# A change to a kernel

A Trainium2 kernel in raw Bass for eight cores. Each change is traced through the code before it is run; then its result is given, and at the end why.

## The inputs

From the reference program:

~~~python
kernel_name = 'mk_rec_standalone_d1_rec_r8_981db7'
_drawn_inputs = setup_inputs
def setup_inputs(seed: int=0):
    np.random.seed(seed)
    _w = jnp.asarray
    def _rec_inputs():
        import jax
        import jax.numpy as jnp
        _rk = jax.random.key(seed)
        r_query = -9.80646e-05 + 1.00041 * jax.random.normal(jax.random.fold_in(_rk, 1), (2048, 128), jnp.float32)
        r_keys = -9.97791e-05 + 0.999858 * jax.random.normal(jax.random.fold_in(_rk, 2), (2048, 200, 128), jnp.float32)
        r_mask = jax.random.randint(jax.random.fold_in(_rk, 3), (2048, 200), 0, 2, jnp.int32)
        return (r_query, r_keys, r_mask)
    r_query, r_keys, r_mask = _rec_inputs()
    def _L0_rec_setup():
        import jax, jax.numpy as jnp
        import numpy as np
        EMBED_DIM = 128
        HIDDEN_DIM = 64
        BATCH = 512
        SEQ_LEN = 200
        NEG_INF = -1000000000.0
        key = jax.random.key(seed)
        ks = jax.random.split(key, 9)
        d, h = (EMBED_DIM, HIDDEN_DIM)
        query = jax.random.normal(ks[0], (BATCH, d), dtype=jnp.float32)
        keys = jax.random.normal(ks[1], (BATCH, SEQ_LEN, d), dtype=jnp.float32)
        mask = jax.random.randint(ks[2], (BATCH, SEQ_LEN), 0, 2, dtype=jnp.int32)
        s1 = 1.0 / np.sqrt(4 * d)
        s2 = 1.0 / np.sqrt(h)
        W1 = jax.random.uniform(ks[3], (4 * d, h), jnp.float32, -s1, s1)
        b1 = jax.random.uniform(ks[4], (h,), jnp.float32, -s1, s1)
        W2 = jax.random.uniform(ks[5], (h, h), jnp.float32, -s2, s2)
        b2 = jax.random.uniform(ks[6], (h,), jnp.float32, -s2, s2)
        W3 = jax.random.uniform(ks[7], (h, 1), jnp.float32, -s2, s2)
        b3 = jax.random.uniform(ks[8], (1,), jnp.float32, -s2, s2)
        return {'query': query, 'keys': keys, 'mask': mask, 'W1': W1, 'b1': b1, 'W2': W2, 'b2': b2, 'W3': W3, 'b3': b3}
    _L0_rec_all = _L0_rec_setup()
    _L0_rec_in = {k: v for k, v in _L0_rec_all.items() if k in ('W1', 'b1', 'W2', 'b2', 'W3', 'b3')}
    del _L0_rec_all
    return {'r_query': r_query, 'r_keys': r_keys, 'r_mask': r_mask, 'L0_rec_W1': _L0_rec_in['W1'], 'L0_rec_b1': _L0_rec_in['b1'], 'L0_rec_W2': _L0_rec_in['W2'], 'L0_rec_b2': _L0_rec_in['b2'], 'L0_rec_W3': _L0_rec_in['W3'], 'L0_rec_b3': _L0_rec_in['b3']}
def setup_inputs(seed=0):
    import zlib
    import numpy as np
    out = dict(_drawn_inputs(seed))
    spreads = {}
    factors = {'L0_rec_b1': 8.0, 'L0_rec_b2': 2.989}
    for name, (base, spread) in spreads.items():
        noise = np.random.default_rng([zlib.crc32(name.encode()), seed]).standard_normal(out[name].shape)
        drawn = base * np.exp(spread * noise) if base else spread * noise
        out[name] = jnp.asarray(drawn.astype(out[name].dtype))
    for name, factor in factors.items():
        out[name] = (out[name] * factor).astype(out[name].dtype)
    return out
~~~

## The kernel

This version passes the check below.

~~~python
from contextlib import ExitStack
import numpy as np
import concourse.bass as bass
import concourse.mybir as mybir
from concourse.alu_op_type import AluOpType as ALU
F32 = mybir.dt.float32
BF16 = mybir.dt.bfloat16
I32 = mybir.dt.int32
ACT = mybir.ActivationFunctionType
AX = mybir.AxisListType
P = 128
NCORES = 8
NEG_INF = -1000000000.0
B, S, D, H = 2048 // NCORES, 200, 128, 64
CB = 16
NCH = B // CB
STEP = CB // 2
NSTEP = B // STEP
QT = 2 * S
RING = 7
MASK_AFTER = 5
PIECES = [(0, 0, 4), (0, 4, 8), (0, 8, 12), (0, 12, 16), (1, 0, 8), (1, 8, 16), (2, 0, 8), (2, 8, 16)]
PARTS = 3
QUADS, R4 = 4, 4
W1_AT, QT_AT, EARLY = 0, 4 * H, 4 * H + B
W2_AT = EARLY
W3_AT, B1_AT, B2_AT, B3_AT = (W2_AT + H + n for n in range(4))
SEL_AT = B3_AT + 1
NOT0_AT, IS2_AT = SEL_AT + R4, SEL_AT + R4 + 1
PARAMS = IS2_AT + 1
WE_ROWS = 88
WE_EARLY, WE_START = 32, 60
FILL_AFTER = (38, 50)
BURST = 2
BANKS = 4
JUNK = 4
WARM = 7
OUT_PARTS = 2
SOFTMAX_OPS = [[[0], [1], []], [[2], [3], [4]], [[5, 6], [], []]]
def l3_step(n):
    return 2 * n + 3
def broadcast_plan():
    units = [(n, u, q) for n in range(NCH) for u in range(2) for q in range(QUADS)]
    plan, place = [], 0
    while sum(map(len, plan)) < len(units):
        done = sum(map(len, plan))
        plan.append([k for k in range(done, min(done + BURST, len(units)))
                     if place >= 2 * l3_step(units[k][0]) + len(SOFTMAX_OPS) + (units[k][0] < NCH - 1)])
        place += 1
    return units, plan
UNITS, PLAN = broadcast_plan()
LAST_STEP = (len(PLAN) + 1) // 2
def units_at(t, place):
    return PLAN[2 * t + place] if 0 <= 2 * t + place < len(PLAN) else []
def row_of(k, j):
    _, u, q = UNITS[k]
    return STEP * (q // 2) + 4 * j + 2 * u + q % 2
HELPED = [110, 112, 114, 116, 118, 121, 123]
def helped_at(t, place):
    return [k for k in units_at(t, place) if k in HELPED]
def summed_through(k):
    return 2 * (k + 1 - sum(x <= k for x in HELPED))
def bank_plan():
    plan, last = {}, {bank: None for bank in range(BANKS)}
    def take(use):
        bank = next(iter(last))
        plan[use] = bank, last.pop(bank)
        last[bank] = use
    for t in range(LAST_STEP):
        if t == NSTEP + 1:
            last = {**{BANKS + j: None for j in range(2)}, **last}
        for n in range(NCH):
            if t == l3_step(n):
                take(("scores", n))
        for k in units_at(t, 0) + units_at(t, 1):
            take(("unit", k))
    return plan
BANK = bank_plan()
def build_program():
    nc = bass.Bass("TRN2", target_bir_lowering=False)
    keys = nc.dram_tensor("keys", (NCH, D, CB * S), F32, kind="ExternalInput").ap()
    params = nc.dram_tensor("params", (P, PARAMS), F32, kind="ExternalInput").ap()
    mask = nc.dram_tensor("mask", (QUADS * R4 * PARTS, NCH, S), I32, kind="ExternalInput").ap()
    out = nc.dram_tensor("out", (D, B), F32, kind="ExternalOutput").ap()
    with ExitStack() as ctx:
        def sb(name, shape, dt=F32):
            return ctx.enter_context(nc.sbuf_tensor(name, shape, dt))
        def ps(name):
            return ctx.enter_context(nc.psum_tensor(name, [P, 512], F32))
        def sem(name):
            return ctx.enter_context(nc.semaphore(name))
        ring = sb("ring", [P, RING, CB * S])
        we = sb("we", [P, B, H])
        par = sb("par", [P, PARAMS])
        mask_sb = sb("mask_sb", [P, NCH, S], I32)
        w_key = sb("w_key", [P, H])
        w_query = sb("w_query", [P, H])
        w3_sb = sb("w3_sb", [P, 2, 32])
        warm = sb("warm", [P, 512], BF16)
        sel = sb("sel", [P, R4, P], BF16)
        neg = sb("neg", [P, 1])
        bias1 = sb("bias1", [P, B // 2])
        h1 = sb("h1", [P, 2, 2, QT])
        h2 = sb("h2", [P, 2, 2, 2, QT])
        sc = sb("sc", [P, 2, S])
        pr = sb("pr", [P, 2, S])
        nmax = sb("nmax", [P, 2])
        rsum = sb("rsum", [P, 2])
        rinv = sb("rinv", [P, 2])
        high = sb("high", [P, S], BF16)
        rest = sb("rest", [P, S])
        middle = sb("middle", [P, S], BF16)
        parts = sb("parts", [P, 2, S], BF16)
        help_prob = [h1[:, x, 0, :] for x in range(2)]
        help_prod = [h1[:, x, 1, :] for x in range(2)]
        junk = sb("junk", [P, JUNK, S])
        out_t = sb("out_t", [P, B])
        w4 = par[:, W1_AT + 3 * H:W1_AT + 4 * H]
        q_t = par[:, QT_AT:QT_AT + B]
        w2 = par[:, W2_AT:W2_AT + H]
        ps_1 = [ps("ps_10"), ps("ps_11")]
        ps_2 = [ps("ps_20"), ps("ps_21")]
        ps_b = [ps(f"ps_b{i}") for i in range(BANKS)] + ps_1
        early_loaded = sem("early_loaded")
        params_loaded = sem("params_loaded")
        mask_loaded = sem("mask_loaded")
        first_keys = [sem(f"first_keys{i}") for i in range(len(PIECES))]
        keys_loaded = [sem(f"keys_loaded{i}") for i in range(RING)]
        w1_ready = sem("w1_ready")
        w1_copied = sem("w1_copied")
        qw_done = sem("qw_done")
        bias1_ready = sem("bias1_ready")
        cleared = sem("cleared")
        warm_ready = sem("warm_ready")
        mask_cleared = sem("mask_cleared")
        w3_ready = sem("w3_ready")
        sel_ready = sem("sel_ready")
        neg_ready = sem("neg_ready")
        filled = sem("filled")
        we_rows = sem("we_rows")
        we_slice = sem("we_slice")
        l1_done = sem("l1_done")
        relu1_done = sem("relu1_done")
        l2_done = sem("l2_done")
        relu2_done = sem("relu2_done")
        l3_done = sem("l3_done")
        masked = sem("masked")
        max_ready = sem("max_ready")
        exp_done = sem("exp_done")
        split = sem("split")
        parts_ready = sem("parts_ready")
        bc_done = sem("bc_done")
        rows_summed = sem("rows_summed")
        help_copied = sem("help_copied")
        help_product = sem("help_product")
        help_summed = sem("help_summed")
        stored = sem("stored")
        block = ctx.enter_context(nc.Block())
        @block.sync
        def _(sp):
            sp.dma_start(par[:, 0:EARLY], params[:, 0:EARLY]).then_inc(early_loaded, 16)
            for i, (n, i0, i1) in enumerate(PIECES):
                sp.dma_start(ring[:, n, i0 * S:i1 * S], keys[n][:, i0 * S:i1 * S]).then_inc(first_keys[i], 16)
                if i == MASK_AFTER:
                    sp.wait_ge(mask_cleared, 1)
                    for q in range(QUADS):
                        sp.dma_start(mask_sb[32 * q:32 * q + R4 * PARTS, :, :],
                                     mask[q * R4 * PARTS:(q + 1) * R4 * PARTS]).then_inc(mask_loaded, 16)
            for n in range(PIECES[-1][0] + 1, NCH):
                if n >= RING:
                    sp.wait_ge(rows_summed, CB * (n - RING + 1))
                sp.dma_start(ring[:, n % RING, :], keys[n]).then_inc(keys_loaded[n % RING], 16)
            for part in range(OUT_PARTS):
                rows = slice(part * B // OUT_PARTS, (part + 1) * B // OUT_PARTS)
                sp.wait_ge(rows_summed, summed_through(rows.stop // 2 - 1))
                if rows.stop == B:
                    sp.wait_ge(help_summed, 2 * len(HELPED))
                sp.dma_start(out[:, rows], out_t[:, rows]).then_inc(stored, 16)
            sp.wait_ge(stored, 16 * OUT_PARTS)
        @block.gpsimd
        def _(pool):
            nc.gpsimd.memset(w3_sb[:, :, :], 0.0).then_inc(cleared, 1)
            nc.gpsimd.memset(mask_sb[:, :, :], 0).then_inc(mask_cleared, 1)
            pool.wait_ge(params_loaded, 16)
            nc.gpsimd.tensor_copy(sel[:, :, :], par[:, SEL_AT:SEL_AT + R4].unsqueeze(2).to_broadcast([P, R4, P])
                                  ).then_inc(sel_ready, 1)
            nc.gpsimd.tensor_scalar(neg[:, :], par[:, B3_AT:B3_AT + 1], -1.0, NEG_INF, ALU.mult, ALU.add).then_inc(neg_ready, 1)
            def fill(n):
                if n == 0:
                    pool.wait_ge(neg_ready, 1)
                if n >= 2:
                    pool.wait_ge(exp_done, n - 1)
                nc.gpsimd.tensor_copy(sc[:, n % 2, :], neg[:, 0:1].to_broadcast([P, S])).then_inc(filled, 1)
            fill(0)
            fill(1)
            pool.wait_ge(w1_ready, 2)
            for h in range(H):
                if h in FILL_AFTER:
                    fill(2 + FILL_AFTER.index(h))
                ins = nc.gpsimd.tensor_scalar(we[:, WE_ROWS:, h], q_t[:, WE_ROWS:], w4[:, h:h + 1], w_key[:, h:h + 1],
                                              ALU.mult, ALU.add)
            ins.then_inc(we_slice, 1)
            for n in range(2 + len(FILL_AFTER), NCH):
                fill(n)
            for x, k in enumerate(HELPED):
                n = UNITS[k][0]
                pool.wait_ge(help_copied, x + 1)
                for j in range(2):
                    if x >= 2:
                        pool.wait_ge(help_summed, 2 * (x - 2) + j + 1)
                    i = row_of(k, j)
                    nc.gpsimd.tensor_tensor(help_prod[x % 2][:, j * S:(j + 1) * S], help_prob[x % 2][:, j * S:(j + 1) * S],
                                            ring[:, n % RING, i * S:(i + 1) * S], ALU.mult).then_inc(help_product, 1)
        @block.scalar
        def _(act):
            act.dma_start(par[:, EARLY:], params[:, EARLY:]).then_inc(params_loaded, 16)
            act.wait_ge(params_loaded, 16)
            act.wait_ge(qw_done, 1)
            nc.scalar.activation(bias1[:, :], ps_2[0][:, 0:B // 2], ACT.Identity,
                                 bias=par[:, B1_AT:B1_AT + 1]).then_inc(bias1_ready, 1)
            act.wait_ge(bias1_ready, 1)
            def relu1(t, j):
                k = 2 * t + j
                act.wait_ge(l1_done, k + 1)
                if t >= 2:
                    act.wait_ge(l2_done, 2 * (t - 1))
                for u in range(2):
                    ins = nc.scalar.activation(h1[:, t % 2, j, u * S:(u + 1) * S], ps_1[k % 2][:, u * S:(u + 1) * S],
                                               ACT.Relu, bias=bias1[:, 2 * k + u:2 * k + u + 1])
                ins.then_inc(relu1_done, 1)
            def relu2(t, half):
                n = t // 2
                act.wait_ge(l2_done, 2 * t + half + 1)
                if n >= 2:
                    act.wait_ge(l3_done, n - 1)
                nc.scalar.activation(h2[:, n % 2, t % 2, half, :], ps_2[half][:, 0:QT], ACT.Relu,
                                     bias=par[:, B2_AT:B2_AT + 1]).then_inc(relu2_done, 1)
            def exps(n):
                act.wait_ge(max_ready, n + 1)
                nc.scalar.activation(pr[:, n % 2, :], sc[:, n % 2, :], ACT.Exp, bias=nmax[:, n % 2:n % 2 + 1],
                                     accum_out=rsum[:, n % 2:n % 2 + 1]).then_inc(exp_done, 1)
            def help_copy(k):
                x = HELPED.index(k)
                act.wait_ge(bc_done, k + 1)
                if x >= 2:
                    act.wait_ge(help_product, 2 * (x - 1))
                nc.scalar.copy(help_prob[x % 2], ps_b[BANK["unit", k][0]][:, 0:QT]).then_inc(help_copied, 1)
            def help_sum(k):
                x = HELPED.index(k)
                for j in range(2):
                    act.wait_ge(help_product, 2 * x + j + 1)
                    r = CB * UNITS[k][0] + row_of(k, j)
                    product = help_prod[x % 2][:, j * S:(j + 1) * S]
                    nc.scalar.activation(product, product, ACT.Copy,
                                         accum_out=out_t[:, r:r + 1]).then_inc(help_summed, 1)
            for t in range(LAST_STEP + 1):
                if t < NSTEP:
                    relu1(t, 0)
                if t < NSTEP:
                    relu1(t, 1)
                for k in helped_at(t, 0):
                    help_copy(k)
                for n in range(NCH):
                    if t == l3_step(n):
                        exps(n)
                if 1 <= t <= NSTEP:
                    for half in range(2):
                        relu2(t - 1, half)
                for k in helped_at(t - 1, 1):
                    help_sum(k)
                for k in helped_at(t, 1):
                    help_copy(k)
                for k in helped_at(t, 0):
                    help_sum(k)
        @block.tensor
        def _(pe):
            pe.wait_ge(warm_ready, 1)
            for _ in range(WARM):
                pe.matmul(ps_b[0][:, :], warm[:, 0:P], warm[:, :], start=True, stop=True)
            pe.wait_ge(w1_ready, 2)
            for half in range(2):
                mm = pe.matmul(ps_2[0][half * H:(half + 1) * H, 0:B // 2], w_query[:, :], q_t[:, half:B:2],
                               start=True, stop=True)
            mm.then_inc(qw_done, 1)
            pe.wait_ge(params_loaded, 16)
            def layer1(t, j):
                k, n = 2 * t + j, t // 2
                i0 = 4 * k % CB
                if n <= PIECES[-1][0]:
                    for i, piece in enumerate(PIECES):
                        if piece[:2] == (n, i0):
                            pe.wait_ge(first_keys[i], 16)
                elif i0 == 0:
                    pe.wait_ge(keys_loaded[n % RING], 16 * (n // RING + (n % RING > PIECES[-1][0])))
                if 4 * k < WE_ROWS:
                    pe.wait_ge(we_rows, k + 1)
                elif 4 * k == WE_ROWS:
                    pe.wait_ge(we_slice, 1)
                if k >= 2:
                    pe.wait_ge(relu1_done, k - 1)
                for u in range(2):
                    for half in range(2):
                        r = 4 * k + 2 * u + half
                        i = r % CB
                        mm = pe.matmul(ps_1[k % 2][half * H:(half + 1) * H, u * S:(u + 1) * S], we[:, r, :],
                                       ring[:, n % RING, i * S:(i + 1) * S], start=True, stop=True)
                mm.then_inc(l1_done, 1)
            def layer2(t):
                pe.wait_ge(relu1_done, 2 * t + 2)
                for half in range(2):
                    if t >= 1:
                        pe.wait_ge(relu2_done, 2 * (t - 1) + half + 1)
                    for j in range(2):
                        mm = pe.matmul(ps_2[half][j * H:(j + 1) * H, 0:QT], w2[half * H:(half + 1) * H, :],
                                       h1[half * H:(half + 1) * H, t % 2, j, :], start=True, stop=True)
                    mm.then_inc(l2_done, 1)
            def free_bank(use, number):
                bank, former = BANK[use, number]
                if former and former[0] == "scores":
                    pe.wait_ge(masked, former[1] + 1)
                elif former and former[1] in HELPED:
                    pe.wait_ge(help_copied, HELPED.index(former[1]) + 1)
                elif former:
                    pe.wait_ge(rows_summed, summed_through(former[1]))
                return ps_b[bank]
            def layer3(n):
                pe.wait_ge(relu2_done, 4 * (n + 1))
                if n == 0:
                    pe.wait_ge(w3_ready, 1)
                bank = free_bank("scores", n)
                for u in range(2):
                    for q in range(QUADS):
                        mm = pe.matmul(bank[32 * q:32 * (q + 1), 0:S], w3_sb[:, u, :],
                                       h2[:, n % 2, q // 2, q % 2, u * S:(u + 1) * S], start=u == 0, stop=u == 1)
                mm.then_inc(l3_done, 1)
            def broadcast(units):
                for k in units:
                    if k == 0:
                        pe.wait_ge(sel_ready, 1)
                    pe.wait_ge(parts_ready, UNITS[k][0] + 1)
                    free_bank("unit", k)
                for j in range(2):
                    for k in units:
                        n, u, q = UNITS[k]
                        mm = pe.matmul(ps_b[BANK["unit", k][0]][:, j * S:(j + 1) * S],
                                       sel[32 * q:32 * (q + 1), 2 * u + j, :], parts[32 * q:32 * (q + 1), n % 2, :],
                                       start=True, stop=True)
                        if j == 1:
                            mm.then_inc(bc_done, 1)
            for t in range(LAST_STEP):
                if t < NSTEP:
                    layer1(t, 0)
                for n in range(NCH):
                    if t == l3_step(n):
                        layer3(n)
                if t < NSTEP:
                    layer1(t, 1)
                broadcast(units_at(t, 0))
                if 1 <= t <= NSTEP:
                    layer2(t - 1)
                broadcast(units_at(t, 1))
        @block.vector
        def _(dve):
            nc.vector.memset(warm[:, :], 0.0).then_inc(warm_ready, 1)
            dve.wait_ge(early_loaded, 16)
            w1 = [par[:, W1_AT + n * H:W1_AT + (n + 1) * H] for n in range(4)]
            w_key_ps = ps_b[BANKS - 1][:, 0:H]
            nc.vector.tensor_tensor(w_key_ps, w1[1], w1[2], ALU.subtract).then_inc(w1_copied, 1)
            nc.vector.tensor_tensor(w_query[:, :], w1[0], w1[2], ALU.add).then_inc(w1_ready, 1)
            nc.vector.tensor_tensor(w_key[:, :], w1[1], w1[2], ALU.subtract).then_inc(w1_ready, 1)
            dve.wait_ge(w1_copied, 1)
            def weights(k):
                for r in range(4 * k, 4 * k + 4):
                    ins = nc.vector.scalar_tensor_tensor(out=we[:, r, :], in0=w4, scalar=q_t[:, r:r + 1],
                                                         in1=w_key_ps if 4 * k < WE_EARLY else w_key[:, :],
                                                         op0=ALU.mult, op1=ALU.add)
                ins.then_inc(we_rows, 1)
            for k in range(WE_EARLY // 4):
                weights(k)
            dve.wait_ge(params_loaded, 16)
            dve.wait_ge(cleared, 1)
            for u in range(2):
                for j in range(2):
                    ins = nc.vector.tensor_copy(w3_sb[j * H:(j + 1) * H, u, 2 * u + j:2 * u + j + R4 * (PARTS - 1) + 1:R4],
                                                par[j * H:(j + 1) * H, W3_AT:W3_AT + 1].to_broadcast([H, PARTS]))
            ins.then_inc(w3_ready, 1)
            dve.wait_ge(w1_ready, 2)
            for k in range(WE_EARLY // 4, WE_START // 4):
                weights(k)
            later = {3: [(weights, 15), (weights, 16)], 4: [(weights, 17), (weights, 18)],
                     5: [(weights, 19)], 6: [(weights, 20), (weights, 21)]}
            def softmax(n, op):
                b = n % 2
                if op == 0:
                    dve.wait_ge(l3_done, n + 1)
                    dve.wait_ge(filled, n + 1)
                    if n == 0:
                        dve.wait_ge(mask_loaded, 16 * QUADS)
                    nc.vector.copy_predicated(sc[:, b, :], mask_sb[:, n, :],
                                              ps_b[BANK["scores", n][0]][:, 0:S]).then_inc(masked, 1)
                elif op == 1:
                    dve.wait_ge(masked, n + 1)
                    nc.vector.tensor_reduce(nmax[:, b:b + 1], sc[:, b, :], AX.X, ALU.max, negate=True).then_inc(max_ready, 1)
                elif op == 2:
                    dve.wait_ge(exp_done, n + 1)
                    nc.vector.reciprocal(rinv[:, b:b + 1], rsum[:, b:b + 1]).then_inc(split, 1)
                elif op == 3:
                    dve.wait_ge(split, 4 * n + 1)
                    nc.vector.tensor_scalar(high[:, :], pr[:, b, :], rinv[:, b:b + 1], par[:, NOT0_AT:NOT0_AT + 1],
                                            ALU.mult, ALU.mult).then_inc(split, 1)
                elif op == 4:
                    dve.wait_ge(split, 4 * n + 2)
                    nc.vector.scalar_tensor_tensor(out=rest[:, :], in0=pr[:, b, :], scalar=rinv[:, b:b + 1],
                                                   in1=high[:, :], op0=ALU.mult, op1=ALU.add).then_inc(split, 1)
                elif op == 5:
                    dve.wait_ge(split, 4 * n + 3)
                    nc.vector.tensor_scalar(middle[:, :], rest[:, :], par[:, IS2_AT:IS2_AT + 1], None, ALU.mult).then_inc(split, 1)
                else:
                    dve.wait_ge(split, 4 * n + 4)
                    nc.vector.tensor_tensor(parts[:, b, :], rest[:, :], middle[:, :], ALU.add).then_inc(parts_ready, 1)
            def sum_rows(k):
                n = UNITS[k][0]
                bank = ps_b[BANK["unit", k][0]]
                dve.wait_ge(bc_done, k + 1)
                for j in range(2):
                    m = summed_through(k) - 2 + j
                    i = row_of(k, j)
                    if m >= JUNK:
                        dve.wait_ge(rows_summed, m - JUNK + 1)
                    nc.vector.scalar_tensor_tensor(
                        out=junk[:, m % JUNK, :], in0=ring[:, n % RING, i * S:(i + 1) * S],
                        scalar=1.0, in1=bank[:, j * S:(j + 1) * S], op0=ALU.mult, op1=ALU.mult,
                        accum_out=out_t[:, CB * n + i:CB * n + i + 1]).then_inc(rows_summed, 1)
            def softmax_at(place, x):
                for n in range(NCH):
                    since = place - 2 * l3_step(n)
                    for op in SOFTMAX_OPS[since][x] if 0 <= since < len(SOFTMAX_OPS) else []:
                        softmax(n, op)
            for t in range(LAST_STEP):
                for place in range(2):
                    ks = units_at(t, place)
                    for x in range(BURST + 1):
                        softmax_at(2 * t + place, x)
                        if x < len(ks) and ks[x] not in HELPED:
                            sum_rows(ks[x])
                for work, *args in later.get(t, []):
                    work(*args)
    return nc
def kernel(r_query, r_keys, r_mask, L0_rec_W1, L0_rec_b1, L0_rec_W2, L0_rec_b2, L0_rec_W3, L0_rec_b3):
    from concourse.bass_utils import run_bass_kernel_spmd
    query, keys, mask = (np.asarray(a) for a in (r_query, r_keys, r_mask))
    w1, b1, w2, b2, w3, b3 = (np.asarray(a) for a in (L0_rec_W1, L0_rec_b1, L0_rec_W2, L0_rec_b2, L0_rec_W3, L0_rec_b3))
    place = np.arange(P) % 32
    sel = ((place[:, None] % R4 == np.arange(R4)) & (place[:, None] < R4 * PARTS)).astype(np.float32)
    not0 = np.where(place >= R4, -1.0, 0.0).astype(np.float32)[:, None]
    is2 = np.where(place >= 2 * R4, -1.0, 0.0).astype(np.float32)[:, None]
    w1_cols = w1.reshape(4, D, H).transpose(1, 0, 2).reshape(D, 4 * H)
    twice = [np.concatenate([a, a], axis=0) for a in (w2, w3.reshape(H, 1), b1.reshape(H, 1), b2.reshape(H, 1))]
    b3_col = np.repeat(b3.reshape(1, 1), P, axis=0)
    in_maps = []
    for core in range(NCORES):
        rows = slice(core * B, (core + 1) * B)
        keys_t = np.ascontiguousarray(keys[rows].reshape(NCH, CB, S, D).transpose(0, 3, 1, 2)).reshape(NCH, D, CB * S)
        params = np.concatenate([w1_cols, query[rows].T, *twice, b3_col, sel, not0, is2], axis=1)
        m = mask[rows].reshape(NCH, 2, 2, 2, 2, S).transpose(1, 4, 3, 2, 0, 5).reshape(QUADS, 1, R4, NCH, S)
        m = np.concatenate([m] * PARTS, axis=1).reshape(QUADS * PARTS * R4, NCH, S)
        in_maps.append({"keys": keys_t, "params": np.ascontiguousarray(params),
                        "mask": np.ascontiguousarray(m)})
    nc = build_program()
    res = run_bass_kernel_spmd(nc, in_maps, core_ids=list(range(NCORES)))
    return np.concatenate([res.results[core]["out"].T for core in range(NCORES)], axis=0)
~~~

## The check

Each version is built for the chip and then run in the instruction-level simulator with its race detector on. The run must end, and the outputs must be finite and agree with the reference within bounds. A version can fail by a data race, a semaphore race, a deadlock, NaN or inf, wrong values, a read of memory that it has not written, or a refusal by the build. The simulator fills memory that was never written with NaN and refuses most reads of bytes that still belong to an earlier tile.

## Change 1, to the kernel above

~~~diff
--- before.py
+++ after.py
@@ -17,30 +17,33 @@
 STEP = CB // 2
 NSTEP = B // STEP
 QT = 2 * S
+SC = S + 1
 RING = 7
-MASK_AFTER = 5
+MASK_AFTER, MASK_FIRST = 5, 3
 PIECES = [(0, 0, 4), (0, 4, 8), (0, 8, 12), (0, 12, 16), (1, 0, 8), (1, 8, 16), (2, 0, 8), (2, 8, 16)]
 PARTS = 3
 QUADS, R4 = 4, 4
+QUAD_ORDER = (0, 2, 1, 3)
 W1_AT, QT_AT, EARLY = 0, 4 * H, 4 * H + B
 W2_AT = EARLY
 W3_AT, B1_AT, B2_AT, B3_AT = (W2_AT + H + n for n in range(4))
 SEL_AT = B3_AT + 1
 NOT0_AT, IS2_AT = SEL_AT + R4, SEL_AT + R4 + 1
 PARAMS = IS2_AT + 1
-WE_ROWS = 88
-WE_EARLY, WE_START = 32, 60
-FILL_AFTER = (38, 50)
+WE_ROWS = 112
+WE_START = 80
+W3_AFTER = 10
+SLICES = (34, 45, 56, 64)
 BURST = 2
 BANKS = 4
 JUNK = 4
 WARM = 7
 OUT_PARTS = 2
-SOFTMAX_OPS = [[[0], [1], []], [[2], [3], [4]], [[5, 6], [], []]]
+SOFTMAX_OPS = [[[0], [1], []], [[2], [], []], [[], [], []]]
 def l3_step(n):
     return 2 * n + 3
 def broadcast_plan():
-    units = [(n, u, q) for n in range(NCH) for u in range(2) for q in range(QUADS)]
+    units = [(n, u, q) for n in range(NCH) for u in range(2) for q in QUAD_ORDER]
     plan, place = [], 0
     while sum(map(len, plan)) < len(units):
         done = sum(map(len, plan))
@@ -55,7 +58,7 @@
 def row_of(k, j):
     _, u, q = UNITS[k]
     return STEP * (q // 2) + 4 * j + 2 * u + q % 2
-HELPED = [110, 112, 114, 116, 118, 121, 123]
+HELPED = [120, 122]
 def helped_at(t, place):
     return [k for k in units_at(t, place) if k in HELPED]
 def summed_through(k):
@@ -97,21 +100,20 @@
         w_query = sb("w_query", [P, H])
         w3_sb = sb("w3_sb", [P, 2, 32])
         warm = sb("warm", [P, 512], BF16)
-        sel = sb("sel", [P, R4, P], BF16)
+        sel = sb("sel", [P, 2, R4, H], BF16)
         neg = sb("neg", [P, 1])
         bias1 = sb("bias1", [P, B // 2])
         h1 = sb("h1", [P, 2, 2, QT])
         h2 = sb("h2", [P, 2, 2, 2, QT])
         sc = sb("sc", [P, 2, S])
-        pr = sb("pr", [P, 2, S])
+        pr = sb("pr", [P, 2, SC])
         nmax = sb("nmax", [P, 2])
         rsum = sb("rsum", [P, 2])
-        rinv = sb("rinv", [P, 2])
-        high = sb("high", [P, S], BF16)
-        rest = sb("rest", [P, S])
-        middle = sb("middle", [P, S], BF16)
-        parts = sb("parts", [P, 2, S], BF16)
-        help_prob = [h1[:, x, 0, :] for x in range(2)]
+        high = sb("high", [P, SC], BF16)
+        rest = sb("rest", [P, SC])
+        middle = sb("middle", [P, SC], BF16)
+        parts = sb("parts", [P, 2, SC], BF16)
+        help_prob = [sb(f"help_prob{x}", [P, 2 * SC])[:, :] for x in range(2)]
         help_prod = [h1[:, x, 1, :] for x in range(2)]
         junk = sb("junk", [P, JUNK, S])
         out_t = sb("out_t", [P, B])
@@ -123,7 +125,7 @@
         ps_b = [ps(f"ps_b{i}") for i in range(BANKS)] + ps_1
         early_loaded = sem("early_loaded")
         params_loaded = sem("params_loaded")
-        mask_loaded = sem("mask_loaded")
+        mask_loaded = [sem("first_mask_loaded"), sem("rest_mask_loaded")]
         first_keys = [sem(f"first_keys{i}") for i in range(len(PIECES))]
         keys_loaded = [sem(f"keys_loaded{i}") for i in range(RING)]
         w1_ready = sem("w1_ready")
@@ -134,6 +136,7 @@
         warm_ready = sem("warm_ready")
         mask_cleared = sem("mask_cleared")
         w3_ready = sem("w3_ready")
+        sel_cleared = sem("sel_cleared")
         sel_ready = sem("sel_ready")
         neg_ready = sem("neg_ready")
         filled = sem("filled")
@@ -147,6 +150,7 @@
         masked = sem("masked")
         max_ready = sem("max_ready")
         exp_done = sem("exp_done")
+        rinv_ready = sem("rinv_ready")
         split = sem("split")
         parts_ready = sem("parts_ready")
         bc_done = sem("bc_done")
@@ -158,15 +162,19 @@
         block = ctx.enter_context(nc.Block())
         @block.sync
         def _(sp):
+            def load_mask(part, n0, n1):
+                for q in range(QUADS):
+                    sp.dma_start(mask_sb[32 * q:32 * q + R4 * PARTS, n0:n1, :],
+                                 mask[q * R4 * PARTS:(q + 1) * R4 * PARTS, n0:n1, :]).then_inc(mask_loaded[part], 16)
             sp.dma_start(par[:, 0:EARLY], params[:, 0:EARLY]).then_inc(early_loaded, 16)
             for i, (n, i0, i1) in enumerate(PIECES):
                 sp.dma_start(ring[:, n, i0 * S:i1 * S], keys[n][:, i0 * S:i1 * S]).then_inc(first_keys[i], 16)
                 if i == MASK_AFTER:
                     sp.wait_ge(mask_cleared, 1)
-                    for q in range(QUADS):
-                        sp.dma_start(mask_sb[32 * q:32 * q + R4 * PARTS, :, :],
-                                     mask[q * R4 * PARTS:(q + 1) * R4 * PARTS]).then_inc(mask_loaded, 16)
+                    load_mask(0, 0, MASK_FIRST)
             for n in range(PIECES[-1][0] + 1, NCH):
+                if n == RING - 1:
+                    load_mask(1, MASK_FIRST, NCH)
                 if n >= RING:
                     sp.wait_ge(rows_summed, CB * (n - RING + 1))
                 sp.dma_start(ring[:, n % RING, :], keys[n]).then_inc(keys_loaded[n % RING], 16)
@@ -180,10 +188,20 @@
         @block.gpsimd
         def _(pool):
             nc.gpsimd.memset(w3_sb[:, :, :], 0.0).then_inc(cleared, 1)
+            nc.gpsimd.memset(sel[:, :, :, :], 0.0).then_inc(sel_cleared, 1)
             nc.gpsimd.memset(mask_sb[:, :, :], 0).then_inc(mask_cleared, 1)
             pool.wait_ge(params_loaded, 16)
-            nc.gpsimd.tensor_copy(sel[:, :, :], par[:, SEL_AT:SEL_AT + R4].unsqueeze(2).to_broadcast([P, R4, P])
-                                  ).then_inc(sel_ready, 1)
+            pool.wait_ge(sel_cleared, 1)
+            pool.wait_ge(mask_cleared, 1)
+            pool.wait_ge(cleared, 1)
+            for q in range(QUADS):
+                if q:
+                    pool.wait_ge(sel_ready, q)
+                rows = slice(32 * q, 32 * (q + 1))
+                nc.gpsimd.tensor_copy(sel[rows, q % 2, :, :],
+                                      par[rows, SEL_AT:SEL_AT + R4].unsqueeze(2).to_broadcast([32, R4, H])
+                                      ).then_inc(sel_ready, 1)
+            pool.wait_ge(sel_ready, QUADS)
             nc.gpsimd.tensor_scalar(neg[:, :], par[:, B3_AT:B3_AT + 1], -1.0, NEG_INF, ALU.mult, ALU.add).then_inc(neg_ready, 1)
             def fill(n):
                 if n == 0:
@@ -191,26 +209,52 @@
                 if n >= 2:
                     pool.wait_ge(exp_done, n - 1)
                 nc.gpsimd.tensor_copy(sc[:, n % 2, :], neg[:, 0:1].to_broadcast([P, S])).then_inc(filled, 1)
-            fill(0)
-            fill(1)
-            pool.wait_ge(w1_ready, 2)
-            for h in range(H):
-                if h in FILL_AFTER:
-                    fill(2 + FILL_AFTER.index(h))
-                ins = nc.gpsimd.tensor_scalar(we[:, WE_ROWS:, h], q_t[:, WE_ROWS:], w4[:, h:h + 1], w_key[:, h:h + 1],
-                                              ALU.mult, ALU.add)
-            ins.then_inc(we_slice, 1)
-            for n in range(2 + len(FILL_AFTER), NCH):
-                fill(n)
-            for x, k in enumerate(HELPED):
-                n = UNITS[k][0]
+            def weights(h0, h1):
+                for h in range(h0, h1):
+                    ins = nc.gpsimd.tensor_scalar(we[:, WE_ROWS:, h], q_t[:, WE_ROWS:], w4[:, h:h + 1], w_key[:, h:h + 1],
+                                                  ALU.mult, ALU.add)
+                if h1 == H:
+                    ins.then_inc(we_slice, 1)
+            def split_parts(n):
+                b = n % 2
+                pool.wait_ge(rinv_ready, n + 1)
+                if n >= 1:
+                    pool.wait_ge(parts_ready, n)
+                nc.gpsimd.tensor_scalar(high[:, :], pr[:, b, :], par[:, NOT0_AT:NOT0_AT + 1], 1.0,
+                                        ALU.mult, ALU.mult).then_inc(split, 1)
+                pool.wait_ge(split, 3 * n + 1)
+                nc.gpsimd.tensor_tensor(rest[:, :], pr[:, b, :], high[:, :], ALU.add).then_inc(split, 1)
+                pool.wait_ge(split, 3 * n + 2)
+                nc.gpsimd.tensor_scalar(middle[:, :], rest[:, :], par[:, IS2_AT:IS2_AT + 1], 1.0,
+                                        ALU.mult, ALU.mult).then_inc(split, 1)
+                pool.wait_ge(split, 3 * n + 3)
+                if n >= 2:
+                    pool.wait_ge(bc_done, 2 * QUADS * (n - 1))
+                nc.gpsimd.tensor_tensor(parts[:, b, :], rest[:, :], middle[:, :], ALU.add).then_inc(parts_ready, 1)
+            def products(k):
+                x, n = HELPED.index(k), UNITS[k][0]
                 pool.wait_ge(help_copied, x + 1)
                 for j in range(2):
                     if x >= 2:
                         pool.wait_ge(help_summed, 2 * (x - 2) + j + 1)
                     i = row_of(k, j)
-                    nc.gpsimd.tensor_tensor(help_prod[x % 2][:, j * S:(j + 1) * S], help_prob[x % 2][:, j * S:(j + 1) * S],
+                    nc.gpsimd.tensor_tensor(help_prod[x % 2][:, j * S:(j + 1) * S],
+                                            help_prob[x % 2][:, j * SC:j * SC + S],
                                             ring[:, n % RING, i * S:(i + 1) * S], ALU.mult).then_inc(help_product, 1)
+            fill(0)
+            fill(1)
+            pool.wait_ge(w1_ready, 2)
+            done = 0
+            for n in range(NCH):
+                upto = SLICES[n] if n < len(SLICES) else H
+                if done < upto:
+                    weights(done, upto)
+                done = upto
+                split_parts(n)
+                if n + 2 < NCH:
+                    fill(n + 2)
+            for k in HELPED:
+                products(k)
         @block.scalar
         def _(act):
             act.dma_start(par[:, EARLY:], params[:, EARLY:]).then_inc(params_loaded, 16)
@@ -237,21 +281,23 @@
                                      bias=par[:, B2_AT:B2_AT + 1]).then_inc(relu2_done, 1)
             def exps(n):
                 act.wait_ge(max_ready, n + 1)
-                nc.scalar.activation(pr[:, n % 2, :], sc[:, n % 2, :], ACT.Exp, bias=nmax[:, n % 2:n % 2 + 1],
+                if n >= 2:
+                    act.wait_ge(parts_ready, n - 1)
+                nc.scalar.activation(pr[:, n % 2, 0:S], sc[:, n % 2, :], ACT.Exp, bias=nmax[:, n % 2:n % 2 + 1],
                                      accum_out=rsum[:, n % 2:n % 2 + 1]).then_inc(exp_done, 1)
             def help_copy(k):
                 x = HELPED.index(k)
                 act.wait_ge(bc_done, k + 1)
                 if x >= 2:
                     act.wait_ge(help_product, 2 * (x - 1))
-                nc.scalar.copy(help_prob[x % 2], ps_b[BANK["unit", k][0]][:, 0:QT]).then_inc(help_copied, 1)
+                nc.scalar.copy(help_prob[x % 2], ps_b[BANK["unit", k][0]][:, 0:2 * SC]).then_inc(help_copied, 1)
             def help_sum(k):
                 x = HELPED.index(k)
                 for j in range(2):
                     act.wait_ge(help_product, 2 * x + j + 1)
                     r = CB * UNITS[k][0] + row_of(k, j)
                     product = help_prod[x % 2][:, j * S:(j + 1) * S]
-                    nc.scalar.activation(product, product, ACT.Copy,
+                    nc.scalar.activation(product, product, ACT.Copy, scale=help_prob[x % 2][:, j * SC + S:(j + 1) * SC],
                                          accum_out=out_t[:, r:r + 1]).then_inc(help_summed, 1)
             for t in range(LAST_STEP + 1):
                 if t < NSTEP:
@@ -322,6 +368,8 @@
                     pe.wait_ge(help_copied, HELPED.index(former[1]) + 1)
                 elif former:
                     pe.wait_ge(rows_summed, summed_through(former[1]))
+                elif bank == BANKS - 1:
+                    pe.wait_ge(we_rows, WE_ROWS // 4)
                 return ps_b[bank]
             def layer3(n):
                 pe.wait_ge(relu2_done, 4 * (n + 1))
@@ -336,25 +384,26 @@
             def broadcast(units):
                 for k in units:
                     if k == 0:
-                        pe.wait_ge(sel_ready, 1)
+                        pe.wait_ge(sel_ready, QUADS)
                     pe.wait_ge(parts_ready, UNITS[k][0] + 1)
                     free_bank("unit", k)
                 for j in range(2):
                     for k in units:
                         n, u, q = UNITS[k]
-                        mm = pe.matmul(ps_b[BANK["unit", k][0]][:, j * S:(j + 1) * S],
-                                       sel[32 * q:32 * (q + 1), 2 * u + j, :], parts[32 * q:32 * (q + 1), n % 2, :],
-                                       start=True, stop=True)
+                        pair = slice(64 * (q // 2), 64 * (q // 2 + 1))
+                        for half in range(2):
+                            mm = pe.matmul(ps_b[BANK["unit", k][0]][half * H:(half + 1) * H, j * SC:(j + 1) * SC],
+                                           sel[pair, q % 2, 2 * u + j, :], parts[pair, n % 2, :],
+                                           start=True, stop=True)
                         if j == 1:
                             mm.then_inc(bc_done, 1)
             for t in range(LAST_STEP):
                 if t < NSTEP:
                     layer1(t, 0)
+                    layer1(t, 1)
                 for n in range(NCH):
                     if t == l3_step(n):
                         layer3(n)
-                if t < NSTEP:
-                    layer1(t, 1)
                 broadcast(units_at(t, 0))
                 if 1 <= t <= NSTEP:
                     layer2(t - 1)
@@ -372,10 +421,10 @@
             def weights(k):
                 for r in range(4 * k, 4 * k + 4):
                     ins = nc.vector.scalar_tensor_tensor(out=we[:, r, :], in0=w4, scalar=q_t[:, r:r + 1],
-                                                         in1=w_key_ps if 4 * k < WE_EARLY else w_key[:, :],
+                                                         in1=w_key_ps,
                                                          op0=ALU.mult, op1=ALU.add)
                 ins.then_inc(we_rows, 1)
-            for k in range(WE_EARLY // 4):
+            for k in range(W3_AFTER):
                 weights(k)
             dve.wait_ge(params_loaded, 16)
             dve.wait_ge(cleared, 1)
@@ -385,39 +434,24 @@
                                                 par[j * H:(j + 1) * H, W3_AT:W3_AT + 1].to_broadcast([H, PARTS]))
             ins.then_inc(w3_ready, 1)
             dve.wait_ge(w1_ready, 2)
-            for k in range(WE_EARLY // 4, WE_START // 4):
+            for k in range(W3_AFTER, WE_START // 4):
                 weights(k)
-            later = {3: [(weights, 15), (weights, 16)], 4: [(weights, 17), (weights, 18)],
-                     5: [(weights, 19)], 6: [(weights, 20), (weights, 21)]}
+            later = {3: [(weights, k) for k in range(20, 24)], 4: [(weights, k) for k in range(24, 28)]}
             def softmax(n, op):
                 b = n % 2
                 if op == 0:
                     dve.wait_ge(l3_done, n + 1)
                     dve.wait_ge(filled, n + 1)
-                    if n == 0:
-                        dve.wait_ge(mask_loaded, 16 * QUADS)
+                    if n in (0, MASK_FIRST):
+                        dve.wait_ge(mask_loaded[n > 0], 16 * QUADS)
                     nc.vector.copy_predicated(sc[:, b, :], mask_sb[:, n, :],
                                               ps_b[BANK["scores", n][0]][:, 0:S]).then_inc(masked, 1)
                 elif op == 1:
                     dve.wait_ge(masked, n + 1)
                     nc.vector.tensor_reduce(nmax[:, b:b + 1], sc[:, b, :], AX.X, ALU.max, negate=True).then_inc(max_ready, 1)
-                elif op == 2:
+                else:
                     dve.wait_ge(exp_done, n + 1)
-                    nc.vector.reciprocal(rinv[:, b:b + 1], rsum[:, b:b + 1]).then_inc(split, 1)
-                elif op == 3:
-                    dve.wait_ge(split, 4 * n + 1)
-                    nc.vector.tensor_scalar(high[:, :], pr[:, b, :], rinv[:, b:b + 1], par[:, NOT0_AT:NOT0_AT + 1],
-                                            ALU.mult, ALU.mult).then_inc(split, 1)
-                elif op == 4:
-                    dve.wait_ge(split, 4 * n + 2)
-                    nc.vector.scalar_tensor_tensor(out=rest[:, :], in0=pr[:, b, :], scalar=rinv[:, b:b + 1],
-                                                   in1=high[:, :], op0=ALU.mult, op1=ALU.add).then_inc(split, 1)
-                elif op == 5:
-                    dve.wait_ge(split, 4 * n + 3)
-                    nc.vector.tensor_scalar(middle[:, :], rest[:, :], par[:, IS2_AT:IS2_AT + 1], None, ALU.mult).then_inc(split, 1)
-                else:
-                    dve.wait_ge(split, 4 * n + 4)
-                    nc.vector.tensor_tensor(parts[:, b, :], rest[:, :], middle[:, :], ALU.add).then_inc(parts_ready, 1)
+                    nc.vector.reciprocal(pr[:, b, S:SC], rsum[:, b:b + 1]).then_inc(rinv_ready, 1)
             def sum_rows(k):
                 n = UNITS[k][0]
                 bank = ps_b[BANK["unit", k][0]]
@@ -429,7 +463,7 @@
                         dve.wait_ge(rows_summed, m - JUNK + 1)
                     nc.vector.scalar_tensor_tensor(
                         out=junk[:, m % JUNK, :], in0=ring[:, n % RING, i * S:(i + 1) * S],
-                        scalar=1.0, in1=bank[:, j * S:(j + 1) * S], op0=ALU.mult, op1=ALU.mult,
+                        scalar=bank[:, j * SC + S:(j + 1) * SC], in1=bank[:, j * SC:j * SC + S], op0=ALU.mult, op1=ALU.mult,
                         accum_out=out_t[:, CB * n + i:CB * n + i + 1]).then_inc(rows_summed, 1)
             def softmax_at(place, x):
                 for n in range(NCH):
~~~

### Trace

1. Hunks in order.
 - Constants: `SC = 201`, `MASK_FIRST = 3`, `QUAD_ORDER`, `WE_ROWS = 112`, `WE_START = 80`, `W3_AFTER`, `SLICES`, a shorter `SOFTMAX_OPS`, and `HELPED = [120, 122]`.
 - Buffers: `sel` becomes [P,2,4,64]; `pr`, `high`, `rest`, `middle` and `parts` get 201 columns; `help_prob` gets its own memory; `rinv` goes.
 - Semaphores: two `mask_loaded`, plus `sel_cleared` and `rinv_ready`.
 - SP: the mask is loaded in two parts.
 - Pool: it builds `sel` by quadrant, runs `split_parts`, and interleaves weights and fills.
 - ACT: `exps` gains a wait; help copy is 402 wide; help sum has a tensor `scale`.
 - PE: `free_bank` gains a wait for bank 3; broadcasts are two 64x64 matmuls per j; `layer1(t, 1)` moves before `layer3`.
 - DVE: all weights read `w_key_ps`, the split leaves, and row sums take their scalar from PSUM.

2. Space. In bytes per partition: ring 89600, we 65536, par 586*4 = 2344, mask 12800, w_key, w_query and w3_sb 768, warm 1024, sel 1024, neg 4, bias1 512, h1 6400, h2 12800, sc 1600, pr 1608, nmax and rsum 16, high, rest, middle and parts 2412, help_prob 3216, junk 3200, out_t 1024. The sum is 205888. The Trainium skill's SBUF page gives about 208 KiB usable, so about 7,000 bytes remain. A broadcast bank holds 2*201 = 402 fp32, under 512. Closed.

3. Plan. `len(SOFTMAX_OPS)` stays 3, so chunk n's units sit at places 4n+10 to 4n+13. Units 0,1 are at place 10 (t=5), and units 120 to 127 at places 70 to 73. `LAST_STEP` is 37. `row_of` reads q from `UNITS`, so the quadrant reorder carries through to the row. Each chunk still has eight units covering 16 rows, so the ring wait `CB * (n - RING + 1)`, at most 144, and the output wait of 128 remain exact. The final wait is `summed_through(127)` = 2*(128-2) = 252, plus help_summed 4; two helped units give four increments.

4. Bank 3. Can PE overwrite `w_key_ps` while DVE still reads it? `bank_plan` gives scores 0 bank 0, scores 1 bank 1, unit 0 bank 2 and unit 1 bank 3 with no former use. The new `pe.wait_ge(we_rows, WE_ROWS // 4)` waits for 28. DVE increments: 10, then 10 (k=10..19), then 4 at t=3 and 4 at t=4, total 28. Can that wait deadlock? PE waits at t=5; DVE's t=3 needs `layer3(0)`, issued at PE t=3, and t=4 has no softmax operation or unit. So 28 arrives.

5. Layer 1 weights. k<28 waits `we_rows` k+1, and k=28 waits `we_slice`. Pool writes rows 112 onwards, in slices 0-34, 34-45, 45-56, 56-64; only the last increments `we_slice`. That slice follows `split_parts(2)`, which needs chunk 2's reciprocal (t=7) and bc_done 8; PE needs the slice at t=14. No cycle.

6. Moving `layer1(t, 1)`. It waits `relu1_done` 2t, meaning relu1(t-1,1), which ACT issues at step t-1. Before that ACT needs step t-2's exps, whose scores PE issued at step t-2. So nothing after the moved call is needed.

7. Pool cycle. `split_parts(n)` waits rinv n+1, parts n, and for n>=2 bc_done 8(n-1), which is all of chunk n-2. Those broadcasts are at places 4n+2 to 4n+5, before chunk n's scores at place 4n+6. For n=2 it is 8; for n=8, 56, broadcast at places 34 to 37 with scores at 38; for n=15, 112. PE needs chunk n's parts at place 4n+10. `fill(n + 2)` waits exp_done n+1, already implied by the reciprocal. DVE op 0 of chunk n needs fill(n), behind split_parts(n-2), whose broadcasts are of chunk n-4. No loop.

8. Overwrites. `split` gets exactly three increments per chunk, matching 3n+1, 3n+2, 3n+3. `high`, `rest` and `middle` of n start after `parts_ready` n, the last reader. `pr[b]` is rewritten by exps(n) after `parts_ready` n-1, chunk n-2. The reciprocal into column S waits exp_done n+1, behind that same wait. `rsum[b]` was read before `rinv_ready`, which precedes parts. `nmax[b]` is rewritten after filled n+1, and fill(n) waited exp_done n-1, the last reader. All closed.

9. Values. Places 0-3: high is 0, rest is pr, parts is bf16(pr). Places 4-7 hold bf16(pr - bf16(pr)), and 8-11 the remainder. Places 12-31 are finite (mask zero, exp(0)=1), and `sel` is zero there. Column 200 holds 1/rsum, split alike. For q=1, `sel[0:64, 1]` is zero on rows 0-31 from the memset and one-hot on rows 32-63, so the K=64 contraction picks only quadrant 1. Pool waits `sel_cleared` before copying; PE waits `sel_ready` 4, so every byte is written first.

10. Matmul tiles. Does a pair collide? The PSUM page of the Trainium skill forbids different row tiles in one bank at the same time. A burst holds q (0,2) or (1,3): rows 0-63 to one bank, rows 64-127 to another. Each unit's two halves are column tiles of one row tile on disjoint partitions. Each j has its own columns with `start=True`, so a cleared bit loses no data. Bank reuse waits on `masked`, `rows_summed` or `help_copied`. Closed.

11. Row sums. in0 is SBUF, in1 is PSUM, and the scalar is a [P,1] fp32 in PSUM. The Trainium skill's PSUM page allows one PSUM tensor input and does not count pointer scalars. The result is (key*rinv)*e. Legal and right.

12. Helped units. 120 is copied at t=35, 122 also, and the sums follow at t=35 and t=36, within the loop to t=37. The copy reads 402 written columns. `scale` is column 200 or 401 of `help_prob`, ordered by `help_product` through Pool's wait on `help_copied`. ACTIVATE takes a per-partition scale; whether Copy with a tensor scale meets a builder objection is not in the printed lines. `help_prod` aliases h1: the last `layer2` is at PE t=32, before bc_done 121. With only two helped units the x>=2 waits vanish and slots do not repeat.

13. Mask. Part 0 covers chunks 0-2 and part 1 covers 3-15, with own semaphores at 64 each. DVE waits at n=0 and n=3. The second load is issued before SP's first ring wait at n=7, and after `mask_cleared`. Closed.

14. Late banks. ps_1 joins at t=33; `layer3(15)` waits relu2_done 64, behind PE's earlier relu1_done 64, so ACT has left those banks. The new bank-3 clause does not touch index 4 or 5.

15. Weighing. No fault was found. The riskiest new access is the broadcast into bank 3 over `w_key_ps`, closed by `pe.wait_ge(we_rows, WE_ROWS // 4)`. The residual doubt is an operand refusal on the scaled Copy or Pool's mixed dtype adds. The forecast is a pass.

Verdict before the run: it passes the check (chance of passing: 85 in 100).

### Result

The version passed the check. It also gave the right result on a Trainium2 chip.

## Why change 1 passed

A near version failed with a semaphore race:

~~~text
SemaphoreRace: DVE (I-2496) waits for semaphore $102 mask_loaded >= 64, which can be met by SP (I-54) (incremented it to 16), SP (I-55) (incremented it to 32), SP (I-56) (incremented it to 48), SP (I-57) (incremented it to 64) and also by SP (I-63) (incremented it to 80), SP (I-64) (incremented it to 96), SP (I-65) (incremented it to 112), SP (I-66) (incremented it to 128): on hardware the wait may pass after either.
~~~

From that version to this one:

~~~diff
--- before.py
+++ after.py
@@ -126,5 +126,5 @@
         early_loaded = sem("early_loaded")
         params_loaded = sem("params_loaded")
-        mask_loaded = sem("mask_loaded")
+        mask_loaded = [sem("first_mask_loaded"), sem("rest_mask_loaded")]
         first_keys = [sem(f"first_keys{i}") for i in range(len(PIECES))]
         keys_loaded = [sem(f"keys_loaded{i}") for i in range(RING)]
@@ -163,8 +163,8 @@
         @block.sync
         def _(sp):
-            def load_mask(n0, n1):
+            def load_mask(part, n0, n1):
                 for q in range(QUADS):
                     sp.dma_start(mask_sb[32 * q:32 * q + R4 * PARTS, n0:n1, :],
-                                 mask[q * R4 * PARTS:(q + 1) * R4 * PARTS, n0:n1, :]).then_inc(mask_loaded, 16)
+                                 mask[q * R4 * PARTS:(q + 1) * R4 * PARTS, n0:n1, :]).then_inc(mask_loaded[part], 16)
             sp.dma_start(par[:, 0:EARLY], params[:, 0:EARLY]).then_inc(early_loaded, 16)
             for i, (n, i0, i1) in enumerate(PIECES):
@@ -172,8 +172,8 @@
                 if i == MASK_AFTER:
                     sp.wait_ge(mask_cleared, 1)
-                    load_mask(0, MASK_FIRST)
+                    load_mask(0, 0, MASK_FIRST)
             for n in range(PIECES[-1][0] + 1, NCH):
                 if n == RING - 1:
-                    load_mask(MASK_FIRST, NCH)
+                    load_mask(1, MASK_FIRST, NCH)
                 if n >= RING:
                     sp.wait_ge(rows_summed, CB * (n - RING + 1))
@@ -444,5 +444,5 @@
                     dve.wait_ge(filled, n + 1)
                     if n in (0, MASK_FIRST):
-                        dve.wait_ge(mask_loaded, 16 * QUADS * (1 + (n > 0)))
+                        dve.wait_ge(mask_loaded[n > 0], 16 * QUADS)
                     nc.vector.copy_predicated(sc[:, b, :], mask_sb[:, n, :],
                                               ps_b[BANK["scores", n][0]][:, 0:S]).then_inc(masked, 1)
~~~

The easiest place to break was the split mask load. SP issues the four DMAs of chunks 0-2 after piece 5, and the four of chunks 3-15 at `n == RING - 1`. No SP wait stands between the two groups, so both can be in flight together.

In this version each group has its own semaphore from `mask_loaded = [sem("first_mask_loaded"), sem("rest_mask_loaded")]`. DVE waits `mask_loaded[n > 0]` for `16 * QUADS` = 64, which only that group's four DMAs can supply.

The near version put all eight on one `mask_loaded`. Its message names the pair: the wait for 64 can be met by SP (I-54) to (I-57), and also by SP (I-63) to (I-66), which take the count to 128. The rule comes from the message and from the DMA page of the Trainium skill: engines finish independently, so a later DMA's early increments can fill an earlier DMA's count when the wait is for less than the total, and the page asks for one semaphore per in-flight slot. `copy_predicated` for chunk 0 could then have read mask bytes not yet landed. That near version on a chip is not run. The kernel before change 1 loaded the whole mask in one group of four, so its single semaphore had only one way to reach 64.

The other risk, bank 3, is held by `pe.wait_ge(we_rows, WE_ROWS // 4)`, that is 28.

The trace in hindsight. The forecast was right. Step 13 decided the near version's point, with "own semaphores at 64 each"; step 15 ranked the bank-3 broadcast higher, and its line does close that risk.

Recounted: 205888 bytes with about 7,000 left, units 120 to 127 at places 70 to 73, 28 `we_rows` increments, the final wait of 252, and `relu2_done` 64.

The pass settles step 12's doubt about Copy with a tensor `scale` and step 15's about Pool's mixed dtype adds. No step leaned on a left-out line.

To carry over. When one group of DMAs is split into two that share a semaphore and no wait separates their issue, check whether the later group's increments can meet the earlier group's wait. Where they can, give each group that can be in flight together its own semaphore.
